# A change to a kernel

A Trainium2 kernel in raw Bass. Each change is traced through the code before it is run; then its result is given, and at the end why.

## The inputs

From the reference program:

~~~python
kernel_name = 'mk_decoder_postln_d1_seqx_r8_f8d048'
~~~

The reference program's inputs, by name, type and shape:

~~~text
x: float32 [32, 56, 128]
ctx_1024: float32 [32, 1500, 128]
L0_attn_Wq: float32 [128, 128]
L0_attn_Wk: float32 [128, 128]
L0_attn_Wv: float32 [128, 128]
L0_attn_Wo: float32 [128, 128]
L0_attn_Ww1: float32 [128, 8]
L0_attn_Ww2: float32 [8, 128]
L0_attn_Wb: float32 [128, 16]
L0_attn_Wf: float32 [128, 16]
L0_attn_delta: float32 [16]
L0_xattn_Wq: float32 [128, 128]
L0_xattn_bq: float32 [128]
L0_xattn_Wk: float32 [128, 128]
L0_xattn_bk: float32 [128]
L0_xattn_Wv: float32 [128, 128]
L0_xattn_bv: float32 [128]
L0_ffn_ln1_g: float32 [128]
L0_ffn_ln1_b: float32 [128]
L0_ffn_w_qkv: float32 [128, 384]
L0_ffn_b_qkv: float32 [384]
L0_ffn_w_o: float32 [128, 128]
L0_ffn_b_o: float32 [128]
L0_ffn_ln2_g: float32 [128]
L0_ffn_ln2_b: float32 [128]
L0_ffn_gate_w: float32 [128, 8]
L0_ffn_gate_b: float32 [8]
L0_ffn_W1: float32 [8, 128, 512]
L0_ffn_b1: float32 [8, 512]
L0_ffn_W2: float32 [8, 512, 128]
L0_ffn_b2: float32 [8, 128]
~~~

## The kernel

This version passes the check below. Parts that the changes do not touch are left out, as marked.

~~~python
from contextlib import ExitStack
import concourse.bass as bass
from concourse import mybir
F32 = mybir.dt.float32
F32R = mybir.dt.float32r
I32 = mybir.dt.int32
ALU = mybir.AluOpType
ACT = mybir.ActivationFunctionType
AX = mybir.AxisListType
NB, NS, D, H = 32, 56, 128, 16
HD = D // H
NT = NB // 2
TP = 2 * NS
NTOK = NB * NS
CH = 4
CW = NTOK // CH
T8 = 8
NK = NS // T8
GB = NB // CH
HB = NB // 2
NCTX = 1500
NCC = 12
CR = NCTX // NCC
CE = 112
QP = 120
NE, FF = 8, 4 * D
FC = FF // 128
NEG = -1.0e30
EPS = 1e-05
FILL = 4
UPPER = -(1 << 12)
SCALE_HD = float(HD) ** -0.5
SCALE_D = float(D) ** -0.5
def live(j, n):
    return not isinstance(j, int) or 0 <= j < n
def past(j, r):
    return not isinstance(j, int) or j >= r
def at(i, n):
    return isinstance(i, int) and i == n
def pipeline(eng, n, skew, lo, unroll, body, first=0, following=None):
    for i in range(first, lo):
        body(i, i % unroll)
    with eng.Fori(lo // unroll, n // unroll, 1) as r:
        for u in range(unroll):
            body(r * unroll + u, u)
    for i in range(n, n + skew):
        body(i, i % unroll)
        if following and 0 <= i - n - 1 < FILL:
            following(i - n - 1)
def build(nc, a, out):
    ctx = ExitStack()
    with ctx:
        def sb(name, shape, dtype=F32):
            return ctx.enter_context(nc.sbuf_tensor(name, shape, dtype))
        def sem(name):
            return ctx.enter_context(nc.semaphore(name))
        ps = ctx.enter_context(nc.psum_tensor("ps", [128, 8, 512], F32))
# ... lines 58 to 78 left out
        BVR, BOR, GBR = rows_b[:, 0:D], rows_b[:, D:2 * D], rows_b[:, 2 * D:]
# ... lines 80 to 82 left out
        with nc.sbuf_tensor("early", [128, 2 * NTOK], F32) as early:
            pass
        xh = sb("xh", [D, NTOK], F32R); xl = sb("xl", [D, NTOK], F32R)
        with nc.sbuf_tensor("xT", [D, 4 * FF], F32) as xT:
# ... lines 87 to 96 left out
        class Region:
            def __init__(self, name, size):
                self.t, self.size = sb(name, [128, size]), size
                self.at = 0
            def take(self, n):
                self.at += n
                assert self.at <= self.size, (self.at, self.size)
                return self.t[:, self.at - n:self.at]
            def restart(self, at=0):
                self.at = at
        R1 = Region("R1", 7 * NTOK + 2 * NTOK)
        R2 = Region("R2", NK * NB * NS)
        qT, kT, wT, bwT, fcT, tmpA, tmpB = (R1.take(NTOK) for _ in range(7))
        halves = R1.at
        Tw = R1.take(2 * HB * NS).rearrange("p (h n) -> p h n", h=2)
        Xw = R1.take(2 * HB * NS).rearrange("p (h n) -> p h n", h=2)
        Tq = early[:, :].rearrange("p (h r n) -> p h r n", h=2, r=2)
        E = R2.take(NK * NB * NS).rearrange("p (k n) -> p k n", k=NK)
        R1.restart(halves)
        pa = R1.take(2 * NK * TP).rearrange("p (r n) -> p r n", r=2)
        paT = R1.take(2 * NK * 128).rearrange("p (r n) -> p r n", r=2)
        vpa = early[:, 0:4 * 640].rearrange("p (r b n) -> p r b n", r=2, b=2)
        oTa = R1.take(2 * TP).rearrange("p (r n) -> p r n", r=2)
        R1.restart(); R2.restart()
        ctxr = R1.take(4 * 2 * NCC * D).rearrange("p (r b n) -> p r b n", r=4, b=2)
        ctx_end = R1.at
        cT = R2.take(2 * 2 * NCTX).rearrange("p (r n) -> p r n", r=2)
        px = R2.take(2 * NCTX).rearrange("p (r n) -> p r n", r=2)
        pxT = R2.take(2 * NCC * QP).rearrange("p (r n) -> p r n", r=2)
        qx = sb("qx", [D, NTOK]); onx = sb("onx", [QP, 2, D])
        ewT = qx[0:NE, :]
        qxs = sb("qxs", [D, 2, TP]); qts = sb("qts", [D, 2, TP]); oxT = sb("oxT", [D, 2, TP])
        R1.restart()
        hs = R1.take(4 * 2 * TP).rearrange("p (r b n) -> p r b n", r=4, b=2)
        qs = R1.take(2 * TP).rearrange("p (r n) -> p r n", r=2)
        km = R1.take(2 * 4 * TP).rearrange("p (r f n) -> p r f n", r=2, f=4)
        pf = R1.take(2 * H * NS).rearrange("p (r n) -> p r n", r=2)
        pfT = R1.take(2 * 8 * QP).rearrange("p (r n) -> p r n", r=2)
        vpf = R1.take(4 * 2 * 384).rearrange("p (r b n) -> p r b n", r=4, b=2)
        ofT = R1.take(2 * TP).rearrange("p (r n) -> p r n", r=2)
        h2s = R1.take(4 * TP).rearrange("p (r n) -> p r n", r=4)
        xm = R1.take(2 * TP).rearrange("p (r n) -> p r n", r=2)
        w1m = R1.take(2 * FF).rearrange("p (r n) -> p r n", r=2)
        R2.restart()
        hid = R2.take(2 * FC * CW).rearrange("p (r f n) -> p r f n", r=2, f=FC)
        fct8 = sb("fct8", [128, NB, NK])
        rowmax = sb("rowmax", [128, NB]); rowsum = sb("rowsum", [128, NK, NB]); rinv = sb("rinv", [128, NK, NB])
        s_const = sem("s_const"); s_link = sem("s_link")
        s_x = sem("s_x"); s_w1 = sem("s_w1")
        s_rep = sem("s_rep")
        s_pe0 = sem("s_pe0"); s_ev0 = sem("s_ev0"); s_wk = sem("s_wk"); s_sq = sem("s_sq"); s_act0 = sem("s_act0"); s_dve0 = sem("s_dve0")
        s_T = sem("s_T"); s_U = sem("s_U"); s_X = sem("s_X"); s_K = sem("s_K"); s_Tq = sem("s_Tq"); s_S = sem("s_S")
        s_shift = sem("s_shift"); s_max = sem("s_max"); s_sub = sem("s_sub"); s_exp = sem("s_exp")
        s_sum = sem("s_sum"); s_rinv = sem("s_rinv"); s_fct = sem("s_fct"); s_fct8 = sem("s_fct8")
        s_first = sem("s_first"); s_v = sem("s_v"); s_vev = sem("s_vev")
        s_out = sem("s_out"); s_w2 = sem("s_w2"); s_prep = sem("s_prep"); s_prep_ev = sem("s_prep_ev")
        a_zero = sem("a_zero"); a_ps = sem("a_ps"); a_tr = sem("a_tr"); a_pt = sem("a_pt"); a_vp = sem("a_vp")
        a_pv = sem("a_pv"); a_o = sem("a_o"); a_wo = sem("a_wo"); a_y = sem("a_y"); a_st = sem("a_st"); a_mv = sem("a_mv")
        a_ln = sem("a_ln"); a_rs = sem("a_rs"); a_x1 = sem("a_x1"); a_xt = sem("a_xt"); a_xe = sem("a_xe"); a_rb = sem("a_rb")
        b_ctx = [sem(f"b_ctx{u}") for u in range(4)]
        b_qx = sem("b_qx"); b_qxe = sem("b_qxe"); b_qxs = sem("b_qxs"); b_qt = sem("b_qt"); b_qte = sem("b_qte"); b_qb = sem("b_qb")
        b_ct = sem("b_ct"); b_cta = sem("b_cta"); b_ctd = sem("b_ctd"); b_sc = sem("b_sc"); b_mx = sem("b_mx"); b_m2 = sem("b_m2")
        b_nb = sem("b_nb"); b_exp = sem("b_exp"); b_ptr = sem("b_ptr"); b_pta = sem("b_pta"); b_ptd = sem("b_ptd"); b_pv = sem("b_pv")
        b_rd = sem("b_rd"); b_on = sem("b_on"); b_ont = sem("b_ont"); b_one = sem("b_one"); b_wv = sem("b_wv"); b_y = sem("b_y")
        b_st = sem("b_st"); b_mv = sem("b_mv"); b_ln = sem("b_ln"); b_rs = sem("b_rs"); b_x2 = sem("b_x2"); b_st2 = sem("b_st2")
        b_mv2 = sem("b_mv2"); b_ln2 = sem("b_ln2"); b_rs2 = sem("b_rs2"); b_h = sem("b_h"); b_ht = sem("b_ht"); b_hte = sem("b_hte")
        b_rb = sem("b_rb")
        c_zero = sem("c_zero"); c_hs = sem("c_hs"); c_qkv = sem("c_qkv"); c_q = sem("c_q"); c_km = sem("c_km"); c_vp = sem("c_vp")
        c_sc = sem("c_sc"); c_mx = sem("c_mx"); c_sub = sem("c_sub"); c_exp = sem("c_exp"); c_sum = sem("c_sum"); c_ri = sem("c_ri")
        c_nrm = sem("c_nrm"); c_ptr = sem("c_ptr"); c_pte = sem("c_pte"); c_pv = sem("c_pv"); c_o = sem("c_o"); c_wo = sem("c_wo")
        c_y = sem("c_y"); c_st = sem("c_st"); c_mv = sem("c_mv"); c_ln = sem("c_ln"); c_rs = sem("c_rs"); c_h = sem("c_h")
        c_ht = sem("c_ht"); c_hte = sem("c_hte"); c_xm = sem("c_xm"); c_xh = sem("c_xh"); c_xl = sem("c_xl"); c_gt = sem("c_gt"); c_lg = sem("c_lg"); c_acc = sem("c_acc")
        m_link = sem("m_link"); m_e = sem("m_e"); m_ew = sem("m_ew"); m_ewt = sem("m_ewt"); m_ewe = sem("m_ewe"); m_b2 = sem("m_b2")
# ... lines 170 to 173 left out
        def tok(t):
            return t[:, 0:NTOK].rearrange("p (b n) -> p b n", n=NS)
        GATES_T, FCT_T = 3, 6
        FCT0 = 512 - NB * NK
        ROW0 = 512 - (2 * D + NE)
        PREP_T = 20
# ... lines 180 to 182 left out
        def _(sp):
            sp.dma_start(res[:, :, :], xflat).then_inc(s_x, 16)
            for t, n in ((wq, "Wq"), (wk, "Wk"), (ww1, "Ww1"), (ww2, "Ww2"), (wv, "Wv"), (wo, "Wo")):
                sp.dma_start(t[:, :], a["L0_attn_" + n]).then_inc(s_w1, 16)
            sp.dma_start(wbf[:, 0:H], a["L0_attn_Wb"]).then_inc(s_w1, 16)
            sp.dma_start(wbf[:, H:2 * H], a["L0_attn_Wf"]).then_inc(s_w1, 16)
            sp.dma_start(delta[:, :], a["L0_attn_delta"].rearrange("(h o) -> h o", o=1).broadcast_to([H, HD]).rearrange("h (d o) -> h d o", o=1)).then_inc(s_w1, 16)
            X, F = "L0_xattn_", "L0_ffn_"
            for t, n in ((xw[:, 0, :], X + "Wq"), (xw[:, 1, :], X + "Wv"), (xw[:, 2, :], X + "Wk"), (wqkv[:, :], F + "w_qkv"),
                         (w_o[:, :], F + "w_o"), (gate_w[:, :], F + "gate_w"), (b2_nat[:, :], F + "b2")):
                sp.dma_start(t, a[n]).then_inc(s_w2, 16)
            sp.dma_start(b1_nat[:, :], a[F + "b1"].rearrange("e (c f) -> (e c) f", f=128)).then_inc(s_w2, 16)
            bqkv = a[F + "b_qkv"].rearrange("(s d o) -> s d o", s=3, o=1)
            for t, v in ((BQ, a[X + "bq"]), (BK, a[X + "bk"]), (G1, a[F + "ln1_g"]), (B1, a[F + "ln1_b"]), (FQ, bqkv[0]),
                         (FK, bqkv[1]), (FV, bqkv[2]), (G2, a[F + "ln2_g"]), (B2, a[F + "ln2_b"])):
                sp.dma_start(t, v if len(v.shape) == 2 else v.rearrange("(d o) -> d o", o=1)).then_inc(s_w2, 16)
            for lo, v in ((0, a[X + "bv"]), (D, a[F + "b_o"]), (2 * D, a[F + "gate_b"])):
                sp.dma_start(rows[:, lo:lo + v.shape[0]], v.rearrange("(o d) -> o d", o=1)).then_inc(s_w2, 16)
            ctx_v = a["ctx_1024"].rearrange("(i two) (p c) d -> i p two (c d)", two=2, c=NCC)
            sp.wait_ge(s_S, 2 * NS)
            sp.wait_ge(s_K, 2 * (NS - 1))
            def context(i, u):
                sp.dma_start(ctxr[0:CE, u], ctx_v[i][0:CE]).then_inc(b_ctx[u], 16)
                sp.dma_start(ctxr[CE:CR, u], ctx_v[i][CE:CR]).then_inc(b_ctx[u], 16)
            for i in range(4):
                context(i, i)
            with sp.Fori(1, NT // 4, 1) as r:
                for u in range(4):
                    sp.wait_ge(b_pv, r * 4 + u - 3)
                    sp.wait_ge(s_S, 2 * NS)
                    context(r * 4 + u, u)
            w1_v = a[F + "W1"]
            w2_v = a[F + "W2"].rearrange("e (c f) d -> e f c d", f=128)
            def expert(e, u):
                sp.dma_start(w1r[:, u, :], w1_v[e]).then_inc(m_w[u], 16)
                sp.dma_start(w2r[:, u], w2_v[e]).then_inc(m_w[u], 16)
            expert(0, 0)
            expert(1, 1)
            with sp.Fori(1, NE // 2, 1) as r:
                for u in range(2):
                    e = r * 2 + u
                    sp.wait_ge(m_w[u], 32)
                    sp.wait_ge(m_out, (e - 1) * CH)
                    expert(e, u)
            oflat = out.rearrange("b n d -> (b n) d").rearrange("(i p) d -> p i d", p=TP)
            for c in range(CH):
                sp.wait_ge(f_y, 4 * (c + 1))
                sp.dma_start(oflat[:, 4 * c:4 * c + 4, :], acc[:, 4 * c:4 * c + 4, :]).then_inc(s_out, 16)
            sp.wait_ge(s_out, 16 * CH)
        NW1 = 9 * 16
        NW2 = 20 * 16
        def stat(u, lo, n=1, rows=TP):
            return small[0:rows, u % 4, lo:lo + n]
# ... lines 236 to 238 left out
        def _(pool):
            links = [0]
            def link(ins):
                links[0] += 1
                ins.then_inc(s_link, 1)
                pool.wait_ge(s_link, links[0])
# ... lines 245 to 283 left out
            K, Q = tok(kT), tok(qT)
            pool.wait_ge(s_wk, 8)
            pool.wait_ge(s_ev0, 20)
            for t in range(NS):
                W = T8 * (t // T8 + 1)
                for half in range(2):
# ... lines 290 to 292 left out
                    if t >= 2:
                        pool.wait_ge(s_S, 2 * (t - 2) + half + 1)
                    o = Tq[:, half, t % 2, 0:HB * W].rearrange("p (b j) -> p b j", j=W)
                    nc.gpsimd.tensor_tensor(o, K[:, bs, 0:W], Q[:, bs, t:t + 1].broadcast_to([128, HB, W]),
                                            ALU.mult).then_inc(s_Tq, 1)
            def rstd(var, eps_sum, out, mv, ln, rs, j):
                pool.wait_ge(mv, j + 1)
                nc.gpsimd.tensor_tensor(eps_sum, var, eps_ln[0:TP, :], ALU.add).then_inc(ln, 1)
                pool.wait_ge(ln, j + 1)
                nc.gpsimd.tensor_tensor(out, eps_sum, minus_half[0:TP, :], ALU.pow).then_inc(rs, 1)
            pool.wait_ge(s_S, 2 * NS)
            pool.wait_ge(s_K, 2 * (NS - 1))
            pool.memset(vpa, 0.0).then_inc(a_zero, 1)
# ... lines 306 to 308 left out
            def body_a(i, u):
                if live(i, NT):
                    if past(i, 2):
                        pool.wait_ge(a_pv, i - 1)
                    for b in range(2):
                        nc.gpsimd.tensor_tensor(
# ... lines 315 to 326 left out
            pipeline(pool, NT, 4, 8, 4, body_a)
            def body_b(i, u):
                if live(i, NT):
                    pool.wait_ge(b_qxe, NT)
# ... lines 331 to 341 left out
            def lower(e, u):
                pool.wait_ge(m_wm, e + 1)
                if past(e, 2):
                    pool.wait_ge(m_hid, CH * FC * (e - 1))
                else:
                    pool.wait_ge(c_hs, NT)
                nc.gpsimd.tensor_tensor(w1l[:, u, :], w1r[:, u, :], w1m[:, u, :], ALU.subtract).then_inc(m_wl, 1)
            def body_c(i, u):
                if at(i, 0):
                    pool.wait_ge(b_pv, NT - 1)
                    pool.memset(vpf, 0.0).then_inc(c_zero, 1)
                if live(i, NT):
                    pool.wait_ge(b_hte, i + 1)
                    if past(i, 4):
                        pool.wait_ge(c_qkv, i - 3)
                    nc.gpsimd.tensor_copy(hs[:, u % 4, :, :].rearrange("p b (r n) -> p b r n", r=2),
                                          xT[:, bass.ts(i, TP)].rearrange("p (b n) -> p b n", b=2).unsqueeze(2)
                                          .broadcast_to([128, 2, 2, NS])).then_inc(c_hs, 1)
                j = i - 5
                if live(j, NT):
                    rstd(stat(u - 5, MV1 + 1), stat(u - 5, LN1), stat(u - 5, RS1), c_mv, c_ln, c_rs, j)
                    pool.wait_ge(c_y, j + 1)
                    pool.wait_ge(b_rb, 2 * NT)
                    nc.gpsimd.tensor_tensor(acc[:, bass.ds(j, 1), :].rearrange("p i d -> p (i d)"), stage[0:TP, (u - 5) % 4, 0, :],
                                            x2n[:, bass.ds(j, 1), :].rearrange("p i d -> p (i d)"), ALU.add).then_inc(c_acc, 1)
                j = i - 2
                if live(j, NT):
                    pool.wait_ge(c_ri, j + 1)
                    p = pf[0:QP, u % 2, :].rearrange("p (h j) -> p h j", h=H)
                    nc.gpsimd.tensor_tensor(p, p, stat(u - 2, HRI, H, QP).unsqueeze(2).broadcast_to([QP, H, NS]),
                                            ALU.mult).then_inc(c_nrm, 1)
                j = i - 6
                if live(j, NT):
                    pool.wait_ge(c_xm, j + 1)
                    nc.gpsimd.tensor_tensor(xl[:, bass.ts(j, TP)], h2s[:, (u - 6) % 4, :], xm[:, u % 2, :],
                                            ALU.subtract).then_inc(c_xl, 1)
                if at(i, NT):
                    lower(0, 0)
                if at(i, NT + 2):
                    lower(1, 1)
            pipeline(pool, NT, 6, 8, 4, body_b, following=lambda k: body_c(k, k))
            pipeline(pool, NT, 7, 8, 4, body_c, first=FILL)
            with pool.Fori(1, NE // 2, 1) as r:
                for u in range(2):
                    lower(r * 2 + u, u)
            for c in range(CH):
                four = slice(4 * c, 4 * c + 4)
                pool.wait_ge(f_mv, 4 * (c + 1))
                nc.gpsimd.tensor_tensor(gs[:, 1, four], gt[:, 1, four, 1], eps_ln[0:TP, :].broadcast_to([TP, 4]), ALU.add).then_inc(f_ln, 1)
                pool.wait_ge(f_ln, c + 1)
                nc.gpsimd.tensor_tensor(gs[:, 2, four], gs[:, 1, four], minus_half[0:TP, :].broadcast_to([TP, 4]), ALU.pow).then_inc(f_rs, 1)
        @block.scalar
        def _(act):
            def chunk(t, c):
                return t[:, c * CW:(c + 1) * CW]
# ... lines 397 to 428 left out
            for k in range(NK - 1):
# ... lines 430 to 436 left out
                W = T8 * (k + 1)
# ... lines 438 to 440 left out
            def last_exponentials(c):
                act.wait_ge(s_sub, NK + c)
                e = E[:, NK - 1, c * CW:(c + 1) * CW]
                nc.scalar.activation(e, e, ACT.Exp).then_inc(s_exp, 1)
# ... lines 445 to 449 left out
            def body_a(i, u):
# ... lines 451 to 453 left out
                if live(i, NT):
                    act.wait_ge(a_tr, i + 1)
                    if past(i, 2):
                        act.wait_ge(a_pv, i - 1)
                    nc.scalar.copy(paT[0:TP, u % 2, :],
                                   ps[0:TP, 2 * (u % 2):2 * (u % 2) + 2, :].rearrange("p b n -> p (b n)")[:, 0:NK * 128])\
# ... lines 460 to 466 left out
                if live(j, NT):
                    act.wait_ge(a_pv, j + 1)
                    if past(j, 2):
                        act.wait_ge(a_wo, j - 1)
                    nc.scalar.copy(oTa[:, (u - 1) % 2, :], ps[:, 4 + (u - 1) % 2, 0:TP]).then_inc(a_o, 1)
                j = i - 4
# ... lines 473 to 475 left out
            pipeline(act, NT, 5, 8, 4, body_a)
            def body_b(i, u):
                if live(i, NT):
                    act.wait_ge(b_qt, i + 1)
# ... lines 480 to 482 left out
                for q in (0, 2, 4):
                    if live(i, NT):
                        act.wait_ge(b_ct, 6 * i + q + 1)
                        b, t = q // 3, q % 3
                        nc.scalar.copy(cT[:, u % 2, b * NCTX + t * 4 * CR:b * NCTX + (t + 1) * 4 * CR],
                                       ps[:, 3, 0:4 * CR]).then_inc(b_cta, 1)
                    j = i - 4
                    if q == 2 and live(j, NT):
# ... lines 491 to 496 left out
                if live(j, NT):
                    for r in range(2):
                        act.wait_ge(b_ptr, 3 * j + r + 1)
                        if r == 0 and past(j, 2):
                            act.wait_ge(b_pv, j - 1)
                        nc.scalar.copy(pxT[0:CR, u % 2, r * 4 * QP:(r + 1) * 4 * QP], ps[0:CR, 5, 0:4 * QP]).then_inc(b_pta, 1)
                j = i - 5
                if live(j, NT):
# ... lines 505 to 516 left out
            def upper_act(e, u):
                act.wait_ge(s_prep_ev, 4)
                if past(e, 2):
                    act.wait_ge(m_relu, CH * FC * (e - 1))
                nc.scalar.copy(b1e[:, u, :], b1T[:, bass.ds(e * FC, FC)]).then_inc(m_b1, 1)
                act.wait_ge(m_wm, e + 1)
                if past(e, 2):
                    act.wait_ge(m_hid, CH * FC * (e - 1))
                else:
                    act.wait_ge(c_hs, NT)
                nc.scalar.copy(w1h[:, u, :], w1m[:, u, :]).then_inc(m_wh, 1)
            def hidden_act(e, u, c):
                n = e * CH + c
                for f in range(FC):
                    if f == 0:
                        act.wait_ge(m_b1, e + 1)
                        if past(n, 2):
                            act.wait_ge(m_out, n - 1)
                    act.wait_ge(m_hid, n * FC + f + 1)
                    nc.scalar.activation(hid[:, c % 2, f, :], ps[:, 1 + f, 0:CW], ACT.Relu,
                                         bias=b1e[:, u, f:f + 1]).then_inc(m_relu, 1)
            def body_c(i, u):
                if live(i, NT):
                    act.wait_ge(c_qkv, i + 1)
                    if past(i, 2):
                        act.wait_ge(c_sc, i - 1)
                    nc.scalar.activation(qs[:, u % 2, :], ps[:, 0, 0:TP], ACT.Identity, bias=FQ).then_inc(c_q, 1)
                j = i - 5
                if live(j, NT):
                    act.wait_ge(c_ht, j + 1)
                    if past(j, 4):
                        act.wait_ge(c_gt, j - 3)
                        act.wait_ge(c_xl, j - 3)
                    nc.scalar.activation(h2s[:, (u - 5) % 4, :], ps[:, 0, 0:TP], ACT.Identity, bias=B2,
                                         scale=G2).then_inc(c_hte, 1)
                j = i - 2
                if live(j, NT):
                    act.wait_ge(c_ptr, j + 1)
                    if past(j, 2):
                        act.wait_ge(c_pv, j - 1)
                    nc.scalar.copy(pfT[0:TP, u % 2, :].rearrange("p (k n) -> p k n", k=2), ps[0:TP, 5:7, 0:4 * QP]).then_inc(c_pte, 1)
                j = i - 1
                if live(j, NT):
                    act.wait_ge(c_sub, j + 1)
                    p = pf[0:QP, (u - 1) % 2, :]
                    nc.scalar.activation(p, p, ACT.Exp, scale=SCALE_HD).then_inc(c_exp, 1)
                j = i - 3
                if live(j, NT):
                    act.wait_ge(c_pv, j + 1)
                    if past(j, 2):
                        act.wait_ge(c_wo, j - 1)
                    nc.scalar.activation(ofT[:, (u - 3) % 2, :], ps[:, 7, 0:TP], ACT.Identity, bias=FV).then_inc(c_o, 1)
                j = i - 6
                if live(j, NT):
                    act.wait_ge(c_xm, j + 1)
                    nc.scalar.copy(xh[:, bass.ts(j, TP)], xm[:, u % 2, :]).then_inc(c_xh, 1)
                if at(i, NT):
                    upper_act(0, 0)
                if at(i, NT + 2):
                    hidden_act(0, 0, 0)
                if at(i, NT + 4):
                    hidden_act(0, 0, 1)
            pipeline(act, NT, 5, 8, 4, body_b, following=lambda k: body_c(k, k))
            pipeline(act, NT, 6, 8, 4, body_c, first=FILL)
            hidden_act(0, 0, 2)
            act.wait_ge(m_link, 12)
            nc.scalar.activation(gs[:, 4, :], gs[:, 4, :], ACT.Exp).then_inc(m_e, 1)
            hidden_act(0, 0, 3)
            upper_act(1, 1)
            for c in range(CH):
                hidden_act(1, 1, c)
            with act.Fori(1, NE // 2, 1) as r:
                for u in range(2):
                    upper_act(r * 2 + u, u)
# ... lines 591 to 593 left out
        def _(dve):
# ... lines 595 to 600 left out
            def cols_of(t, c):
                return t[:, c * CW:(c + 1) * CW]
# ... lines 603 to 614 left out
            def beta_w():
                dve.wait_ge(s_act0, 3)
                dve.scalar_tensor_tensor(bwT[:, :], bwT[:, :], 2.0, wT[:, :], ALU.mult, ALU.mult).then_inc(s_dve0, 1)
                dve.wait_ge(s_dve0, 2)
            def gates():
                dve.wait_ge(s_act0, 6)
                dve.scalar_tensor_tensor(tmpA[:, :], fcT[:, :], 0.0, tmpA[:, :], ALU.min, ALU.subtract).then_inc(s_dve0, 1)
                dve.wait_ge(s_dve0, 3)
                dve.wait_ge(s_first, 1)
                dve.tensor_tensor_scan(fcT[:, :], tmpB[:, :], tmpA[:, :], 0.0, ALU.mult, ALU.add).then_inc(s_dve0, 1)
            def gates_by_query():
                dve.wait_ge(s_fct, 1)
                dve.tensor_copy(fct8[:, :, :], ps[:, 0, FCT0:].rearrange("p (b k) -> p b k", k=NK)).then_inc(s_fct8, 1)
            def step_T(t, half):
                bs = slice(half * HB, (half + 1) * HB)
                if t >= 2:
                    dve.wait_ge(s_K, 2 * (t - 2) + half + 1)
                dve.tensor_tensor(Tw[:, half, 0:HB * t].rearrange("p (b j) -> p b j", j=t), K[:, bs, 0:t],
                                  Wv[:, bs, t:t + 1].broadcast_to([128, HB, t]), ALU.mult).then_inc(s_T, 1)
            def shift(k, bs, n):
                m, f = rowmax[:, bs], fct8[:, bs, k:k + 1].rearrange("p b k -> p (b k)")
                dve.tensor_tensor(m, m, f, ALU.add).then_inc(s_shift, 1)
                dve.wait_ge(s_shift, 2 * n + 1)
                dve.tensor_tensor(m, m, f, ALU.subtract).then_inc(s_shift, 1)
                dve.wait_ge(s_shift, 2 * n + 2)
            def softmax_logits(k):
                W = T8 * (k + 1)
                e = E[:, k, :].rearrange("p (b j) -> p b j", j=NS)
                if k == 0:
                    dve.wait_ge(s_const, 3)
                    dve.wait_ge(s_fct8, 1)
                dve.wait_ge(s_S, 2 * T8 * (k + 1))
                if k == NK - 1:
                    return
                S = ps[:, 4:8, 0:GB * W].rearrange("p c (b j) -> p c b j", j=W)
# ... lines 650 to 655 left out
            def last_part(c, part):
                k, bs = NK - 1, slice(c * GB, (c + 1) * GB)
                e = E[:, k, c * CW:(c + 1) * CW].rearrange("p (b j) -> p b j", j=NS)
                if part == 0:
                    S = ps[:, 4 + c, 0:CW].rearrange("p (b j) -> p b j", j=NS)
# ... lines 661 to 670 left out
            def softmax_sum(k):
                W = T8 * (k + 1)
                e = E[:, k, :].rearrange("p (b j) -> p b j", j=NS)
                dve.wait_ge(s_exp, k + 1)
                dve.tensor_reduce(rowsum[:, k, :], e[:, :, 0:W], AX.X, ALU.add).then_inc(s_sum, 1)
                dve.wait_ge(s_sum, k + 1)
                dve.reciprocal(rinv[:, k, :], rowsum[:, k, :]).then_inc(s_rinv, 1)
# ... lines 678 to 708 left out
            last_part(3, 0)
            dve.wait_ge(s_S, 2 * NS)
            def body_a(i, u):
                for c in range(1, CH):
# ... lines 713 to 733 left out
                if live(j, NT):
                    y = stage[0:TP, (u - 3) % 4, 0, :]
                    dve.wait_ge(a_wo, j + 1)
                    dve.tensor_tensor(y, ps[0:TP, 6, 0:D], res[:, bass.ds(j, 1), :].rearrange("p i d -> p (i d)"), ALU.add).then_inc(a_y, 1)
                    dve.wait_ge(a_y, j + 1)
# ... lines 739 to 743 left out
            def normalise(i, u):
                j = i - 3
                if live(j, NT):
                    dve.wait_ge(b_exp, j + 1)
                    dve.reciprocal(stat(u - 3, RDN, 1, QP), stat(u - 3, DEN, 1, QP)).then_inc(b_rd, 1)
                    dve.wait_ge(b_rd, j + 1)
                    dve.wait_ge(b_pv, j + 1)
                    if past(j, 2):
                        dve.wait_ge(b_ont, j - 1)
                    dve.tensor_scalar(onx[:, (u - 3) % 2, :], ps[0:QP, 6, 0:D], stat(u - 3, RDN, 1, QP), None,
                                      ALU.mult).then_inc(b_on, 1)
            def residual(i, u, y):
                j = i - 4
                if live(j, NT):
                    dve.wait_ge(b_wv, j + 1)
                    dve.tensor_tensor(y, ps[0:TP, 7, 256:384], res[:, bass.ds(j, 1), :].rearrange("p i d -> p (i d)"), ALU.add).then_inc(b_y, 1)
                    dve.wait_ge(b_y, j + 1)
                    dve.bn_stats(stat(u, ST1, 6), y).then_inc(b_st, 1)
                    dve.wait_ge(s_vev, 2)
                    dve.wait_ge(b_st, j + 1)
                    dve.bn_aggr(stat(u, MV1, 2), stat(u, ST1, 6)).then_inc(b_mv, 1)
            def body_b(i, u):
                y, x2, h = (stage[0:TP, u % 4, k, :] for k in range(3))
                if live(i, NT):
                    dve.wait_ge(b_qte, i + 1)
                    dve.tensor_copy(stat(u, QB, 1, QP), ps[0:QP, 7, TP:TP + 1]).then_inc(b_qb, 1)
                for q in (1, 3, 5):
                    if live(i, NT):
# ... lines 772 to 775 left out
                        dve.tensor_copy(cT[:, u % 2, b * NCTX + t * 4 * CR:b * NCTX + (t + 1) * 4 * CR],
                                        ps[:, 4, 0:4 * CR]).then_inc(b_ctd, 1)
                    if q == 3:
                        normalise(i, u)
                        residual(i, u, y)
                j = i - 1
                if live(j, NT):
                    dve.wait_ge(b_sc, j + 1)
                    dve.tensor_reduce(stat(u - 1, MX, 1, QP), ps[0:QP, 0:3, 0:4 * CR], AX.XY, ALU.max).then_inc(b_mx, 1)
                    dve.wait_ge(b_mx, j + 1)
                    dve.tensor_scalar(stat(u - 1, M2, 1, QP), stat(u - 1, MX, 1, QP), stat(u - 1, QB, 1, QP), None,
# ... lines 787 to 791 left out
                if live(j, NT):
                    dve.wait_ge(b_ptr, 3 * j + 3)
                    if past(j, 2):
                        dve.wait_ge(b_pv, j - 1)
                    dve.tensor_copy(pxT[0:CR, u % 2, 2 * 4 * QP:], ps[0:CR, 5, 0:4 * QP]).then_inc(b_ptd, 1)
                j = i - 4
                if live(j, NT):
# ... lines 799 to 811 left out
            def upper(e, u):
                dve.wait_ge(m_w[u], 16 * (e - u) + 32)
                if past(e, 2):
                    dve.wait_ge(m_wh, e - 1)
                    dve.wait_ge(m_wl, e - 1)
                dve.tensor_scalar(w1m[:, u, :].bitcast(I32), w1r[:, u, :].bitcast(I32), UPPER, None,
                                  ALU.bitwise_and).then_inc(m_wm, 1)
            def body_c(i, u):
                if live(i, NT):
                    dve.wait_ge(c_q, i + 1)
# ... lines 822 to 874 left out
                    if past(j, 4):
                        dve.wait_ge(c_ht, j - 3)
                    dve.tensor_scalar(h, y, stat(u, MV1), stat(u, RS1), ALU.subtract, ALU.mult).then_inc(c_h, 1)
                j = i - 1
                if live(j, NT):
                    dve.wait_ge(c_exp, j + 1)
                    dve.tensor_reduce(stat(u - 1, HSM, H, QP), p.rearrange("p (h j) -> p h j", j=NS), AX.X, ALU.add).then_inc(c_sum, 1)
                    dve.wait_ge(c_sum, j + 1)
                    dve.reciprocal(stat(u - 1, HRI, H, QP), stat(u - 1, HSM, H, QP)).then_inc(c_ri, 1)
            pipeline(dve, NT, 5, 8, 4, body_b, following=lambda k: body_c(k, k))
            dve.wait_ge(b_pv, NT)
            for e in range(2):
                upper(e, e)
            pipeline(dve, NT, 6, 8, 4, body_c, first=FILL)
            links = [0]
            def link(ins):
                links[0] += 1
                ins.then_inc(m_link, 1)
                dve.wait_ge(m_link, links[0])
            dve.wait_ge(c_lg, NT)
            def wide(x):
                return x.unsqueeze(2).broadcast_to([TP, NT, NE])
            iota_w = iota8[:, :].unsqueeze(1).broadcast_to([TP, NT, NE])
            eq, val, one1, l2, one2 = (gt[:, k, :, :] for k in range(5))
            def largest(logits, top, one):
                link(dve.tensor_reduce(top, logits, AX.X, ALU.max))
                link(dve.tensor_tensor(eq, logits, wide(top), ALU.is_equal))
                link(dve.scalar_tensor_tensor(val, eq, -float(NE), iota_w, ALU.mult, ALU.add))
                link(dve.tensor_reduce(gs[:, 5, :], val, AX.X, ALU.min))
                link(dve.tensor_tensor(one, val, wide(gs[:, 5, :]), ALU.is_equal))
# ... lines 905 to 929 left out
            def weigh(e, c):
                n = e * CH + c
                dve.wait_ge(m_out, n + 1)
                if past(n, CH):
                    dve.wait_ge(m_acc, 4 * (n - 3))
                for k in range(4):
                    t = acc[:, 4 * c + k, :]
                    dve.scalar_tensor_tensor(t, ps[0:TP, 5 + c % 2, k * D:(k + 1) * D],
                                             ew[:, 4 * c + k, bass.ds(e, 1)], t, ALU.mult, ALU.add).then_inc(m_acc, 1)
            def spread(c):
                dve.wait_ge(m_ewt, c + 1)
                dve.tensor_copy(ewT[:, c * CW:(c + 1) * CW], ps[0:NE, 7 * (1 - c % 2), 0:CW]).then_inc(m_ewe, 1)
            def second_bias(c):
                dve.wait_ge(m_b2, c + 1)
                dve.wait_ge(m_acc, 4 * (c + 1))
                t = acc[:, 4 * c:4 * c + 4, :]
                dve.tensor_tensor(t, t, ps[0:TP, 7 * (1 - c % 2), :].rearrange("p (i d) -> p i d", d=D), ALU.add).then_inc(m_acc0, 1)
# ... lines 947 to 978 left out
        def _(pe):
# ... lines 980 to 985 left out
            def project(w, src, bank, evacuated, need):
                for c in range(CH):
                    pe.wait_ge(evacuated, need + c)
                    pe.matmul(ps[0:w.shape[1], bank + c, 0:CW], w, src[0:w.shape[0], c * CW:(c + 1) * CW],
                              start=True, stop=True).then_inc(s_pe0, 1)
# ... lines 991 to 1001 left out
            def gates_by_query_pe():
                pe.wait_ge(s_dve0, 4)
                F = fcT[:, :].rearrange("p (b k t) -> p b k t", k=NK, t=T8)
                for t in range(T8):
                    mm = pe.matmul(ps[:, 0, FCT0:], fc_win[:, (7 - t) * H:(15 - t) * H], F[:, :, :, t],
                                   start=(t == 0), stop=(t == T8 - 1))
                mm.then_inc(s_fct, 1)
                pe.wait_ge(s_fct8, 1)
            def weights_pe():
                pe.wait_ge(s_w2, NW2)
                pe.transpose(ps[:, 1, 2 * D:3 * D], xw[:, 0, :], ident[:, :])
                pe.transpose(ps[:, 1, 3 * D:4 * D], xw[:, 1, :], ident[:, :]).then_inc(s_prep, 1)
                pe.wait_ge(s_prep_ev, 2)
            def rows_pe():
                pe.transpose(ps[:, 2, 2 * D:2 * D + NE * FC], b1_nat[:, :], ident[0:NE * FC, 0:NE * FC])
                pe.matmul(ps[0:TP, 3, ROW0:], ones_row[:, :], rows[:, :], start=True, stop=True).then_inc(s_prep, 1)
                pe.wait_ge(s_prep_ev, 4)
            def reduce_U(t, half):
                pe.wait_ge(s_T, 2 * (t - 1) + half + 1)
                if t == FCT_T and half == 0:
                    gates_by_query_pe()
                if t == PREP_T:
                    rows_pe() if half else weights_pe()
                for c in range(2):
                    mm = pe.matmul(ps[:, 2 * half + c, 0:GB * t], blockones[:, :],
                                   Tw[:, half, c * GB * t:(c + 1) * GB * t], start=True, stop=True)
                mm.then_inc(s_U, 1)
            def reduce_S(t, half):
# ... lines 1030 to 1037 left out
                if t % T8 == T8 - 1:
                    for c in range(2 * half, 2 * half + 2):
                        pe.matmul(ps[:, 4 + c, 0:GB * W], fc_neg[:, :], tok(fcT)[:, c * GB:(c + 1) * GB, 0:W],
                                  start=False, stop=False)
                        mm = pe.matmul(ps[:, 4 + c, 0:GB * W].rearrange("p (b j) -> p b j", j=W)[:, :, T8 * k:W], ident[:, :],
                                       causal8[:, :].unsqueeze(1).broadcast_to([128, GB, T8]), start=False, stop=True)
                mm.then_inc(s_S, 1)
            for t in range(NS):
                for half in range(2):
# ... lines 1047 to 1057 left out
            def body_a(i, u):
# ... lines 1059 to 1067 left out
                if live(j, NT):
                    pe.wait_ge(a_o, j + 1)
                    if past(j, 1):
                        pe.wait_ge(a_y, j)
                    pe.matmul(ps[0:TP, 6, 0:D], oTa[:, u % 2, :], wo[:, :], start=True, stop=True).then_inc(a_wo, 1)
                j = i - 5
                if live(j, NT):
# ... lines 1075 to 1077 left out
                if live(j, NT):
# ... lines 1079 to 1083 left out
                    for b in range(2):
                        for hh in range(4):
                            for g in range(4):
                                h = 4 * g + hh
                                mm = pe.matmul(ps[32 * g:32 * g + 32, 4 + v, b * NS:(b + 1) * NS],
                                               vpa[0:TP, v, b, g * 160 + hh * 32:g * 160 + hh * 32 + 32],
                                               paT[0:TP, v, h:NK * 128:H], start=(hh == 0), stop=(hh == 3),
                                               tile_position=(0, 32 * g))
                    mm.then_inc(a_pv, 1)
                j = i - 4
                if live(j, NT):
# ... lines 1095 to 1103 left out
            def outputs_b(j, uj, q):
                if live(j, NT):
                    w = uj % 2
                    if q < 2:
                        pe.wait_ge(b_pta, 2 * j + q + 1)
                    else:
                        pe.wait_ge(b_ptd, j + 1)
                    if q == 0 and past(j, 1):
                        pe.wait_ge(b_on, j)
                    for c in range(4 * q, 4 * q + 4):
                        for b in range(2):
                            mm = pe.matmul(ps[64 * b:64 * b + NS, 6, 0:D], pxT[0:CR, w, c * QP + 64 * b:c * QP + 64 * b + NS],
                                           ctxr[0:CR, uj % 4, b, c * D:(c + 1) * D],
                                           start=(c == 0), stop=(c == NCC - 1))
                    if q == 2:
                        mm.then_inc(b_pv, 1)
            def probs_b(j, v, r):
                if live(j, NT):
                    pe.wait_ge(b_exp, j + 1)
                    if r > 0:
                        pe.wait_ge(b_pta, 2 * j + r)
                    elif past(j, 1):
                        pe.wait_ge(b_ptd, j)
                    for k in range(4):
                        c = 4 * r + k
                        mm = pe.transpose(ps[0:CR, 5, k * QP:(k + 1) * QP], px[0:QP, v, c * CR:(c + 1) * CR],
                                          ident[0:QP, 0:QP])
                    mm.then_inc(b_ptr, 1)
            def body_b(i, u):
# ... lines 1133 to 1139 left out
                    pe.matmul(ps[:, 7, 0:TP], xw[:, 2, :], qxs[:, v, :], start=True, stop=True)
                    for b in range(2):
                        mm = pe.matmul(ps[64 * b:64 * b + NS, 7, TP:TP + 1], qxs[:, v, b * NS:(b + 1) * NS], BK,
                                       start=True, stop=True)
                    mm.then_inc(b_qt, 1)
                for q in range(6):
                    b, t = q // 3, q % 3
                    if live(i, NT):
                        if q == 0:
                            pe.wait_ge(b_ctx[u], 8 * (i - u) + 32)
                        evacuated = b_ctd if q % 2 else b_cta
                        if q >= 2 or past(i, 1):
                            pe.wait_ge(evacuated, 3 * i + q // 2)
                        for k in range(4):
                            c = 4 * t + k
                            mm = pe.transpose(ps[:, 3 + q % 2, k * CR:(k + 1) * CR], ctxr[0:CR, u, b, c * D:(c + 1) * D],
                                              ident[0:CR, 0:CR])
                        mm.then_inc(b_ct, 1)
                    if q == 5:
                        probs_b(i - 2, v, 0)
                    j = i - 1
                    if q % 2 == 1 and live(j, NT):
                        if q == 1:
                            pe.wait_ge(b_cta, 3 * (j + 1))
                            pe.wait_ge(b_ctd, 3 * (j + 1))
# ... lines 1165 to 1198 left out
            def hidden(e, u, c):
                n = e * CH + c
                if c == 0:
                    pe.wait_ge(m_wl, e + 1)
                    pe.wait_ge(m_wh, e + 1)
                for f in range(FC):
                    if past(n, 1):
                        pe.wait_ge(m_relu, FC * (n - 1) + f + 1)
                    for part, (w, x) in enumerate(((w1h, xh), (w1h, xl), (w1l, xh))):
                        mm = pe.matmul(ps[:, 1 + f, 0:CW], w[:, u, f * 128:(f + 1) * 128],
                                       x[:, c * CW:(c + 1) * CW], start=(part == 0), stop=(part == 2))
                    mm.then_inc(m_hid, 1)
            def outputs(e, u, c):
                n = e * CH + c
                if c == 0:
                    pe.wait_ge(m_w[u], 16 * (e - u) + 32)
                pe.wait_ge(m_relu, FC * (n + 1))
                if past(n, 2):
                    pe.wait_ge(m_acc, 4 * (n - 1))
                for k in range(4):
                    for f in range(FC):
                        mm = pe.matmul(ps[0:TP, 5 + c % 2, k * D:(k + 1) * D], hid[:, c % 2, f, k * TP:(k + 1) * TP],
                                       w2r[:, u, f, :], start=(f == 0), stop=(f == FC - 1))
                mm.then_inc(m_out, 1)
            def scores_c(j, u, b):
                for g in range(4):
                    rs = slice(32 * g, 32 * g + 32)
                    mm = pe.matmul(ps[64 * b:64 * b + NS, 1 + g, 0:4 * NS], qs[rs, u % 2, b * NS:(b + 1) * NS],
                                   km[rs, u % 2, :, b * NS:(b + 1) * NS], start=True, stop=True,
                                   tile_position=(32 * g, 64 * b))
                if b == 1:
                    mm.then_inc(c_sc, 1)
            def body_c(i, u):
                v = u % 2
                if at(i, 0):
# ... lines 1234 to 1316 left out
                    pe.wait_ge(c_xh, 4)
                    pe.wait_ge(c_xl, 4)
                    hidden(0, 0, 0)
                if at(i, NT + 4):
                    pe.wait_ge(c_xh, 8)
                    pe.wait_ge(c_xl, 8)
                    hidden(0, 0, 1)
                    pe.wait_ge(c_pte, NT)
                    outputs(0, 0, 0)
            pipeline(pe, NT, 5, 8, 4, body_b, following=lambda k: body_c(k, k))
            pipeline(pe, NT, 6, 8, 4, body_c, first=FILL)
            def spread_pe(c):
                for i in range(4):
                    mm = pe.transpose(ps[0:NE, 7 * (1 - c % 2), i * TP:(i + 1) * TP], ew[:, 4 * c + i, :], ident[0:TP, 0:TP])
                mm.then_inc(m_ewt, 1)
            def second_bias_pe(c):
                for i in range(4):
                    t = 4 * c + i
                    mm = pe.matmul(ps[0:TP, 7 * (1 - c % 2), i * D:(i + 1) * D], ewT[:, t * TP:(t + 1) * TP], b2_nat[:, :],
                                   start=True, stop=True)
                mm.then_inc(m_b2, 1)
# ... lines 1338 to 1373 left out
_INS = ["x", "ctx_1024"] + ["L0_attn_" + n for n in ("Wq", "Wk", "Wv", "Wo", "Ww1", "Ww2", "Wb", "Wf", "delta")] + \
# ... lines 1375 to 1377 left out
def kernel(**inputs):
# ... lines 1379 to 1384 left out
    for name in _INS:
        v = _np.ascontiguousarray(inputs[name])
        arrays["in_" + name] = v
        args[name] = nc.dram_tensor("in_" + name, v.shape, _mybir.dt.from_np(v.dtype), kind="ExternalInput").ap()
    o = nc.dram_tensor("out_0", (NB, NS, D), _mybir.dt.float32, kind="ExternalOutput").ap()
# ... lines 1390 to 1393 left out
~~~

## The check

Each version is built for the chip and then run in the instruction-level simulator with its race detector on. The run must end, and the outputs must be finite and agree with the reference within bounds. A version can fail by a data race, a semaphore race, a deadlock, NaN or inf, wrong values, a read of memory that it has not written, or a refusal by the build. The simulator fills memory that was never written with NaN and refuses most reads of bytes that still belong to an earlier tile.

## Change 1, to the kernel above

~~~diff
--- before.py
+++ after.py
@@ -22,6 +22,7 @@
 NCC = 12
 CR = NCTX // NCC
 CE = 112
+SLOTS = 5
 QP = 120
 NE, FF = 8, 4 * D
 FC = FF // 128
@@ -45,6 +46,11 @@
             body(r * unroll + u, u)
     for i in range(n, n + skew):
         body(i, i % unroll)
+        if following and 0 <= i - n - 1 < FILL:
+            following(i - n - 1)
+def straight(n, skew, body, following=None):
+    for i in range(n + skew):
+        body(i, i)
         if following and 0 <= i - n - 1 < FILL:
             following(i - n - 1)
 def build(nc, a, out):
@@ -118,7 +124,7 @@
         vpa = early[:, 0:4 * 640].rearrange("p (r b n) -> p r b n", r=2, b=2)
         oTa = R1.take(2 * TP).rearrange("p (r n) -> p r n", r=2)
         R1.restart(); R2.restart()
-        ctxr = R1.take(4 * 2 * NCC * D).rearrange("p (r b n) -> p r b n", r=4, b=2)
+        ctxr = R1.take(SLOTS * 2 * NCC * D).rearrange("p (r b n) -> p r b n", r=SLOTS, b=2)
         ctx_end = R1.at
         cT = R2.take(2 * 2 * NCTX).rearrange("p (r n) -> p r n", r=2)
         px = R2.take(2 * NCTX).rearrange("p (r n) -> p r n", r=2)
@@ -153,7 +159,7 @@
         a_zero = sem("a_zero"); a_ps = sem("a_ps"); a_tr = sem("a_tr"); a_pt = sem("a_pt"); a_vp = sem("a_vp")
         a_pv = sem("a_pv"); a_o = sem("a_o"); a_wo = sem("a_wo"); a_y = sem("a_y"); a_st = sem("a_st"); a_mv = sem("a_mv")
         a_ln = sem("a_ln"); a_rs = sem("a_rs"); a_x1 = sem("a_x1"); a_xt = sem("a_xt"); a_xe = sem("a_xe"); a_rb = sem("a_rb")
-        b_ctx = [sem(f"b_ctx{u}") for u in range(4)]
+        b_ctx = [sem(f"b_ctx{u}") for u in range(SLOTS)]
         b_qx = sem("b_qx"); b_qxe = sem("b_qxe"); b_qxs = sem("b_qxs"); b_qt = sem("b_qt"); b_qte = sem("b_qte"); b_qb = sem("b_qb")
         b_ct = sem("b_ct"); b_cta = sem("b_cta"); b_ctd = sem("b_ctd"); b_sc = sem("b_sc"); b_mx = sem("b_mx"); b_m2 = sem("b_m2")
         b_nb = sem("b_nb"); b_exp = sem("b_exp"); b_ptr = sem("b_ptr"); b_pta = sem("b_pta"); b_ptd = sem("b_ptd"); b_pv = sem("b_pv")
@@ -204,13 +210,13 @@
             def context(i, u):
                 sp.dma_start(ctxr[0:CE, u], ctx_v[i][0:CE]).then_inc(b_ctx[u], 16)
                 sp.dma_start(ctxr[CE:CR, u], ctx_v[i][CE:CR]).then_inc(b_ctx[u], 16)
-            for i in range(4):
-                context(i, i)
-            with sp.Fori(1, NT // 4, 1) as r:
-                for u in range(4):
-                    sp.wait_ge(b_pv, r * 4 + u - 3)
-                    sp.wait_ge(s_S, 2 * NS)
-                    context(r * 4 + u, u)
+            for i in range(NT):
+                if i == SLOTS - 1:
+                    sp.wait_ge(a_pv, NT)
+                    sp.wait_ge(a_wo, NT)
+                if i >= SLOTS:
+                    sp.wait_ge(b_pv, i - SLOTS + 1)
+                context(i, i % SLOTS)
             w1_v = a[F + "W1"]
             w2_v = a[F + "W2"].rearrange("e (c f) d -> e f c d", f=128)
             def expert(e, u):
@@ -379,7 +385,7 @@
                     lower(0, 0)
                 if at(i, NT + 2):
                     lower(1, 1)
-            pipeline(pool, NT, 6, 8, 4, body_b, following=lambda k: body_c(k, k))
+            straight(NT, 6, body_b, following=lambda k: body_c(k, k))
             pipeline(pool, NT, 7, 8, 4, body_c, first=FILL)
             with pool.Fori(1, NE // 2, 1) as r:
                 for u in range(2):
@@ -576,7 +582,7 @@
                     hidden_act(0, 0, 0)
                 if at(i, NT + 4):
                     hidden_act(0, 0, 1)
-            pipeline(act, NT, 5, 8, 4, body_b, following=lambda k: body_c(k, k))
+            straight(NT, 5, body_b, following=lambda k: body_c(k, k))
             pipeline(act, NT, 6, 8, 4, body_c, first=FILL)
             hidden_act(0, 0, 2)
             act.wait_ge(m_link, 12)
@@ -881,7 +887,7 @@
                     dve.tensor_reduce(stat(u - 1, HSM, H, QP), p.rearrange("p (h j) -> p h j", j=NS), AX.X, ALU.add).then_inc(c_sum, 1)
                     dve.wait_ge(c_sum, j + 1)
                     dve.reciprocal(stat(u - 1, HRI, H, QP), stat(u - 1, HSM, H, QP)).then_inc(c_ri, 1)
-            pipeline(dve, NT, 5, 8, 4, body_b, following=lambda k: body_c(k, k))
+            straight(NT, 5, body_b, following=lambda k: body_c(k, k))
             dve.wait_ge(b_pv, NT)
             for e in range(2):
                 upper(e, e)
@@ -1113,7 +1119,7 @@
                     for c in range(4 * q, 4 * q + 4):
                         for b in range(2):
                             mm = pe.matmul(ps[64 * b:64 * b + NS, 6, 0:D], pxT[0:CR, w, c * QP + 64 * b:c * QP + 64 * b + NS],
-                                           ctxr[0:CR, uj % 4, b, c * D:(c + 1) * D],
+                                           ctxr[0:CR, uj % SLOTS, b, c * D:(c + 1) * D],
                                            start=(c == 0), stop=(c == NCC - 1))
                     if q == 2:
                         mm.then_inc(b_pv, 1)
@@ -1146,13 +1152,13 @@
                     b, t = q // 3, q % 3
                     if live(i, NT):
                         if q == 0:
-                            pe.wait_ge(b_ctx[u], 8 * (i - u) + 32)
+                            pe.wait_ge(b_ctx[u % SLOTS], 32 * (i // SLOTS) + 32)
                         evacuated = b_ctd if q % 2 else b_cta
                         if q >= 2 or past(i, 1):
                             pe.wait_ge(evacuated, 3 * i + q // 2)
                         for k in range(4):
                             c = 4 * t + k
-                            mm = pe.transpose(ps[:, 3 + q % 2, k * CR:(k + 1) * CR], ctxr[0:CR, u, b, c * D:(c + 1) * D],
+                            mm = pe.transpose(ps[:, 3 + q % 2, k * CR:(k + 1) * CR], ctxr[0:CR, u % SLOTS, b, c * D:(c + 1) * D],
                                               ident[0:CR, 0:CR])
                         mm.then_inc(b_ct, 1)
                     if q == 5:
@@ -1323,7 +1329,7 @@
                     hidden(0, 0, 1)
                     pe.wait_ge(c_pte, NT)
                     outputs(0, 0, 0)
-            pipeline(pe, NT, 5, 8, 4, body_b, following=lambda k: body_c(k, k))
+            straight(NT, 5, body_b, following=lambda k: body_c(k, k))
             pipeline(pe, NT, 6, 8, 4, body_c, first=FILL)
             def spread_pe(c):
                 for i in range(4):
~~~

### Trace

1. The hunks in order.
 - `SLOTS = 5` is new.
 - `straight` unrolls in Python with `body(i, i)` and the same `following` test.
 - `ctxr` goes from 4 to 5 slots in `R1`.
 - `b_ctx` goes from 4 to 5 semaphores.
 - The SP loader becomes an unrolled loop over `NT` = 16 tiles, with waits on `a_pv`, `a_wo` and `b_pv`.
 - `body_b` on pool, act, dve and pe runs under `straight`.
 - The PV matmul reads slot `uj % SLOTS`. The context wait and transposes use `u % SLOTS`.
 - No line of any `body_c` changes.

2. Space. `R1` holds 9*1792 = 16128 floats and five slots take 5*3072 = 15360, so the assert in `take` holds. `R1` itself does not grow. One more semaphore is added; the chip has 256, and the full count is not printed.

3. Does slot 4 damage phase A? Slot 4 is floats 12288..15360. `pa` is 12544..14112, `paT` 14112..15904, `oTa` 15904..16128. Tile 4 is the first user, and before it SP executes `sp.wait_ge(a_pv, NT)`. The PV matmul of phase A is the last reader of `paT`, and each `paT` copy waits `a_tr`, so the `pa` transposes are done as well. `oTa` lies beyond slot 4. `Tw`, `Xw` and the tail of `tmpB` belong to the stage ended by the `s_S` and `s_K` waits ahead of the loader. This closes at the `a_pv` wait.

4. Loader counts.
 - Tile 5 reuses slot 0 after `b_pv >= 1`, which means tile 0 has been multiplied.
 - Tile 10 waits 6, so tile 5 is done. Tile 15 waits 11, so tile 10 is done.
 - PE waits `32 * (i // SLOTS) + 32`: 32 for tile 0, 64 for tile 5, 96 for tile 10, 128 for tile 15. Each load adds two times 16.
 - The next load in a slot starts only after the previous tile's PV, which itself follows the full wait. No increments of two tiles mix, so the warning of the Trainium skill's DMA page about two transfers sharing a semaphore does not bite.
 - A deadlock through `a_pv` would need phase A to wait on context; no printed phase A wait does.

5. `u` under `straight` is the tile number. Uses such as `u % 2`, `u % 4` and `(u - 3) % 4` keep their value. `live`, `past` and `at` accept Python integers. `uj` at the calls of `outputs_b` is left out. If it is the tile number it selects slot `j % 5`; nothing more is claimed.

6. Which tile is last in which slot? Before the change, tiles 12, 13, 14, 15 ended in slots 0, 1, 2, 3. Now tiles 11, 12, 13, 14 end in slots 1, 2, 3, 4, and tile 15 is in slot 0, floats 0..3072. What does phase C place there? After `R1.restart()`: `hs` 0..896, `qs` 896..1120, `km` 1120..2016, `pf` 2016..3808, `pfT` 3808..5728, `vpf` 5728..8800, `ofT` 8800..9024, `h2s` 9024..9472, `xm` 9472..9696, `w1m` 9696..10720. So `hs`, `qs`, `km` and most of `pf` now lie over tile 15. They used to lie over tile 12.

7. What guards the first `hs` write? Pool `body_c` is printed there: `pool.wait_ge(b_pv, NT - 1)` is 15, so tiles 0..14 are done, not tile 15. Then comes `pool.wait_ge(b_hte, i + 1)` with i = 0, met by tile 0's evacuation long before. The write `hs[:, 0]` covers floats 0..224 on 128 partitions. Tile 15's PV reads `ctxr[0:CR, 0, b, c * D:(c + 1) * D]`; for b = 0, c = 0 and 1 those are floats 0..256. The same bytes are involved.
 The memset of `vpf` at 5728..8800 touches slots 1 and 2, holding tiles 11 and 12, so that one is covered.

8. Could earlier pool code order tile 15's PV before `body_c(0)`? `following(0)` runs after `body_b(17)`. Part of pool `body_b` is left out. Per-tile LayerNorm at that point cannot reach tile 15, because DVE's `residual` handles j = i - 4, which is 13 at i = 17. `b_qxe` concerns the query projection only. Nothing printed supplies `b_pv >= 16`.

9. Where does PE issue tile 15's PV? Its call site is left out, so both positions are taken.
 - If it precedes PE's `body_c(0)`, the PV is queued or running while pool needs only `b_pv >= 15`. The `hs` write and the PV read are then unordered.
 - If it falls in `body_b(18)`, after PE's `body_c(0)`, then the `hs(0)` write may be ordered ahead of it through `c_hs`, which would corrupt values without being a race in itself. The other phase C writes are examined next for that case.

10. ACT's `qs` write at i = 0 waits `c_qkv >= 1` and fills floats 896..1008. The PV for c = 7, b = 0 reads 896..1024. PE raises `c_qkv` before reaching that PV, and ACT has no printed wait for `b_pv >= 16`. Only PV's own `b_pta` waits might order it behind ACT. ACT's `pxT` copy uses slot `u % 2` for tile j, so j has the parity of i, but its exact lag is left out.

11. DVE is firmer. `normalise` at i = 18 waits `b_pv >= 16`, and PV's last part waits `b_ptd >= 16`, so DVE's `pxT` copy for tile 15 must come before that. Its slot `u % 2` must match PE's `w`, the parity of j, and `b_ptr` cannot be ready much earlier, so it sits at i = 17, ahead of DVE's `body_c(0)`. DVE's `body_c(0)` then starts with `dve.wait_ge(c_q, i + 1)` while `normalise(18)` has not run. Phase C buffers it fills, such as `km` at 1120 onward, lie over tile 15 (0..3072). The exact write lines are left out, but no printed edge holds `km` behind all of PV 15. DVE's `dve.wait_ge(b_pv, NT)` comes only after the whole `straight` call, too late for `following(0)`.

12. Remaining places. `upper` writes `w1m` in slot 3, after `b_pv >= 16`. `h2s` and `xm` lie in slots 2 and 3, last holding tiles 12 and 13, safer than before. PSUM banks and their waits are untouched by the diff. Each new operand is the same kind as before.

13. Weighing. The loader and the slot 4 overlap close. The fault is the slot rotation: 16 tiles over 5 slots puts the last tile under `hs`, `qs`, `km` and `pf`, while phase C still waits for only 15 finished PVs. Pool, ACT and DVE writes are not ordered with PE's reads of tile 15. Wrong values could follow too, but the unordered access is expected to be reported first. The forecast is a data race.

Verdict before the run: it fails with a data race (chance of passing: 4 in 100).

### Result

The version failed with a data race.

~~~text
RaceCondition: Single-core race (core 0)
READ(R1) without proper synchronization with prior op WRITE(R1) which is Pool instruction #322, but this READ is only synchronized with Pool instructions through #318.
Prior Instruction I-942 :  PL TensorCopy wait:S[b_hte]>=1 out=[dt.float32@R1_set:[[16128, 128], [1, 224]]] in=[dt.float32@xT_set:[[2048, 128], [56, 2], [0, 2], [1, 56]]]  update:S[c_hs]++1
Current Instruction I-8262 :  PE Matmult wait:S[b_on]>=15 out=[dt.float32@ps_set+3072:[[4096, 56], [1, 128]]] in=[dt.float32@R1_set:[[16128, 125], [1, 128]], dt.float32@R2_set+10440:[[12544, 125], [1, 56]]] start_tensor_calc=True stop_tensor_calc=False tile_size=(128, 64) tile_position=(0, 0) 
~~~

## Trying a fix

Steps 6 to 9 found it: I-942 is the `hs` copy, Pool #322; I-8262, with `b_on` 15, is tile 15's first PV matmul, reading offset 0, synchronized only through #318. A repair can keep phase C off slot 0; waiting for `b_pv` 16 risks a cycle through `c_hs`.

~~~diff
--- before.py
+++ after.py
@@ -133,5 +133,5 @@
         ewT = qx[0:NE, :]
         qxs = sb("qxs", [D, 2, TP]); qts = sb("qts", [D, 2, TP]); oxT = sb("oxT", [D, 2, TP])
-        R1.restart()
+        R1.restart(2 * NCC * D)
         hs = R1.take(4 * 2 * TP).rearrange("p (r b n) -> p r b n", r=4, b=2)
         qs = R1.take(2 * TP).rearrange("p (r n) -> p r n", r=2)
~~~

Phase C moves to floats 3072..13792 of 16128, over tiles 11 to 14. Pool's `b_pv >= 15` covers them, and the `qs` write follows `c_hs` through `c_qkv`. Tile 15 keeps slot 0 to itself. `xm` and `w1m` now overlap the old `pa` range, whose readers ended before tile 4's load. Left-out uses of fixed `R1` offsets, or a second fault in unprinted phase C lines, remain the risk. A pass is expected. Chance of passing: 87 in 100.

The patched version passed the check.

The pass confirms that moving phase C clears the reported pair and exposes no second fault; it was not run on a chip. This cures the fault and adds no wait; five slots and the unrolling stay. Floats 0..3072 go unused in phase C. The cycle through `c_hs` is a guess at left-out PE lines, and no run tested a wait for `b_pv` 16.

## Why change 1 failed

The deciding rule is in the code: a wait for 15 finished PVs does not cover the 16th. Before the change tile 15 sat in slot 3 and slot 0 last held tile 12, which 15 PVs cover. The Trainium skill's page "Trainium Architecture — The Big Picture" calls unsynchronised access by independent engines a real hazard, so a chip could overwrite tile 15's context before it is read.

The trace in hindsight. Steps 6 and 7 decided it, and both hold. Step 5's doubt about `uj` is settled: tile 15's PV reads slot 0.

Steps 9 to 11 rested on left-out lines. The report fits step 9's first branch: at least the first part of PV 15 likely precedes PE's `body_c(0)`. Matmuls complete in program order, so if all of PV 15 does, `c_qkv`, and through it `c_q`, would order ACT's `qs` and DVE's `pf` behind it. Step 13's "Pool, ACT and DVE writes are not ordered" is therefore proved only for Pool, and likely false for ACT's `qs` (not run). In the patched version `qs`, `km` and `pf` overlie tiles 11 and 12, so the second fault suspected in steps 10 and 11 is absent.

To carry over. When the slot count of a ring changes, recompute which tile each slot holds last. Then check that every later write laid over a slot is ordered behind the last read of that tile, by the writer's own wait or through another engine's.
